# Semaphore layout for the row write-out, routing and gate hand-offs of the two-layer hybrid block

A Trainium2 kernel in raw Bass, reviewed for correctness before it was run.

## The reference

~~~python
import numpy as np
import jax
import jax.numpy as jnp
def _softmax(x, axis=-1):
    return jax.nn.softmax(x, axis=axis)
def _gelu(x):
    return jax.nn.gelu(x, approximate=True)
def _silu(x):
    return jax.nn.silu(x)
def _sigmoid(x):
    return jax.nn.sigmoid(x)
def _layernorm(x, axis=-1, eps=1e-05):
    m = jnp.mean(x, axis=axis, keepdims=True)
    v = jnp.var(x, axis=axis, keepdims=True)
    return (x - m) / jnp.sqrt(v + eps)
def _scatter_add(tgt, idx, src, axis=0):
    return tgt.at[idx].add(src)
def _segment_sum(src, seg, n):
    return jax.ops.segment_sum(src, seg, n)
kernel_name = 'mk_hybrid_d1_jaxref_r8_04bc92'
def setup_inputs(seed: int=0):
    np.random.seed(seed)
    _w = jnp.asarray
    def _L0_attn_a_setup():
        import jax, jax.numpy as jnp
        import numpy as np
        from jax import lax
        def _phi(x):
            return jax.nn.elu(x) + 1.0
        key = jax.random.key(seed)
        ks = jax.random.split(key, 5)
        B, T, D, H = (8, 512, 128, 64)
        x = jax.random.normal(ks[0], (B, T, D), dtype=jnp.float32)
        W_q = jax.random.normal(ks[1], (D, H), dtype=jnp.float32) * (1.0 / np.sqrt(D))
        W_k = jax.random.normal(ks[2], (D, H), dtype=jnp.float32) * (1.0 / np.sqrt(D))
        W_v = jax.random.normal(ks[3], (D, H), dtype=jnp.float32) * (1.0 / np.sqrt(D))
        W_o = jax.random.normal(ks[4], (H, D), dtype=jnp.float32) * (1.0 / np.sqrt(H))
        return {'x': x, 'W_q': W_q, 'W_k': W_k, 'W_v': W_v, 'W_o': W_o}
    _L0_attn_a_in = _L0_attn_a_setup()
    def _L0_attn_b_setup():
        import jax, jax.numpy as jnp
        import numpy as np
        from jax import lax
        B, S, H = (8, 512, 128)
        key = jax.random.key(seed)
        ks = jax.random.split(key, 9)
        x = jax.random.normal(ks[0], (B, S, H), dtype=jnp.float32)
        time_decay = jax.random.normal(ks[1], (H,), dtype=jnp.float32) * 0.01
        time_mix_k = jnp.ones((H,), dtype=jnp.float32) * 0.5
        time_mix_v = jnp.ones((H,), dtype=jnp.float32) * 0.5
        time_mix_r = jnp.ones((H,), dtype=jnp.float32) * 0.5
        sc = 1.0 / np.sqrt(H)
        Wk = jax.random.uniform(ks[2], (H, H), jnp.float32, -sc, sc)
        Wv = jax.random.uniform(ks[3], (H, H), jnp.float32, -sc, sc)
        Wr = jax.random.uniform(ks[4], (H, H), jnp.float32, -sc, sc)
        Wo = jax.random.uniform(ks[5], (H, H), jnp.float32, -sc, sc)
        return {'x': x, 'time_decay': time_decay, 'time_mix_k': time_mix_k, 'time_mix_v': time_mix_v, 'time_mix_r': time_mix_r, 'Wk': Wk, 'Wv': Wv, 'Wr': Wr, 'Wo': Wo}
    _L0_attn_b_in = _L0_attn_b_setup()
    def _L0_ffn_setup():
        import jax, jax.numpy as jnp
        import numpy as np
        D_MODEL = 128
        D_FF = 512
        N_EXPERTS = 8
        INIT_SCALE = 0.1
        def _trunc_normal(key, shape, std):
            return std * jax.random.truncated_normal(key, -2.0, 2.0, shape, dtype=jnp.float32)
        key = jax.random.key(seed)
        ks = jax.random.split(key, 5)
        x = jax.random.normal(ks[0], (4, 128, D_MODEL), dtype=jnp.float32)
        router_W = _trunc_normal(ks[1], (D_MODEL, N_EXPERTS), INIT_SCALE / np.sqrt(D_MODEL))
        router_b = jnp.zeros((N_EXPERTS,), dtype=jnp.float32)
        W1 = _trunc_normal(ks[2], (N_EXPERTS, D_MODEL, D_FF), INIT_SCALE / np.sqrt(D_MODEL))
        b1 = jnp.zeros((N_EXPERTS, D_FF), dtype=jnp.float32)
        W2 = _trunc_normal(ks[3], (N_EXPERTS, D_FF, D_MODEL), INIT_SCALE / np.sqrt(D_FF))
        b2 = jnp.zeros((N_EXPERTS, D_MODEL), dtype=jnp.float32)
        return {'x': x, 'router_W': router_W, 'router_b': router_b, 'W1': W1, 'b1': b1, 'W2': W2, 'b2': b2}
    _L0_ffn_in = _L0_ffn_setup()
    _d = {'L0_attn_a_x': _L0_attn_a_in['x'], 'L0_attn_a_W_q': _L0_attn_a_in['W_q'], 'L0_attn_a_W_k': _L0_attn_a_in['W_k'], 'L0_attn_a_W_v': _L0_attn_a_in['W_v'], 'L0_attn_a_W_o': _L0_attn_a_in['W_o'], 'L0_attn_b_time_decay': _L0_attn_b_in['time_decay'], 'L0_attn_b_time_mix_k': _L0_attn_b_in['time_mix_k'], 'L0_attn_b_time_mix_v': _L0_attn_b_in['time_mix_v'], 'L0_attn_b_time_mix_r': _L0_attn_b_in['time_mix_r'], 'L0_attn_b_Wk': _L0_attn_b_in['Wk'], 'L0_attn_b_Wv': _L0_attn_b_in['Wv'], 'L0_attn_b_Wr': _L0_attn_b_in['Wr'], 'L0_attn_b_Wo': _L0_attn_b_in['Wo'], 'L0_ffn_router_W': _L0_ffn_in['router_W'], 'L0_ffn_router_b': _L0_ffn_in['router_b'], 'L0_ffn_W1': _L0_ffn_in['W1'], 'L0_ffn_b1': _L0_ffn_in['b1'], 'L0_ffn_W2': _L0_ffn_in['W2'], 'L0_ffn_b2': _L0_ffn_in['b2']}
    _x0 = _d['L0_attn_a_x']
    _d['L0_attn_a_x'] = jax.random.normal(jax.random.fold_in(jax.random.key(seed), 1), (4, 1024, 128), dtype=_x0.dtype)
    del _x0
    return _d
def reference(L0_attn_a_x, L0_attn_a_W_q, L0_attn_a_W_k, L0_attn_a_W_v, L0_attn_a_W_o, L0_attn_b_time_decay, L0_attn_b_time_mix_k, L0_attn_b_time_mix_v, L0_attn_b_time_mix_r, L0_attn_b_Wk, L0_attn_b_Wv, L0_attn_b_Wr, L0_attn_b_Wo, L0_ffn_router_W, L0_ffn_router_b, L0_ffn_W1, L0_ffn_b1, L0_ffn_W2, L0_ffn_b2):
    def _L0_attn_a_ref(x, W_q, W_k, W_v, W_o):
        import jax, jax.numpy as jnp
        import numpy as np
        from jax import lax
        def _phi(x):
            return jax.nn.elu(x) + 1.0
        B, T, D = x.shape
        H = W_q.shape[1]
        q = _phi(jnp.einsum('btd,dh->bth', x, W_q))
        k = _phi(jnp.einsum('btd,dh->bth', x, W_k))
        v = jnp.einsum('btd,dh->bth', x, W_v)
        qT = jnp.swapaxes(q, 0, 1)
        kT = jnp.swapaxes(k, 0, 1)
        vT = jnp.swapaxes(v, 0, 1)
        S0 = jnp.zeros((B, H, H), dtype=x.dtype)
        z0 = jnp.zeros((B, H), dtype=x.dtype)
        def step(carry, inp):
            S, z = carry
            q_t, k_t, v_t = inp
            S = S + k_t[:, :, None] * v_t[:, None, :]
            z = z + k_t
            o_t = jnp.einsum('bij,bj->bi', S, q_t)
            denom = jnp.maximum(jnp.sum(z * q_t, axis=-1, keepdims=True), 1e-06)
            return ((S, z), o_t / denom)
        (_, _), oT = lax.scan(step, (S0, z0), (qT, kT, vT))
        o = jnp.swapaxes(oT, 0, 1)
        return jnp.einsum('bth,hd->btd', o, W_o)
    def _L0_attn_b_ref(x, time_decay, time_mix_k, time_mix_v, time_mix_r, Wk, Wv, Wr, Wo):
        import jax, jax.numpy as jnp
        import numpy as np
        from jax import lax
        B, S, H = (8, 512, 128)
        d = jnp.exp(-jnp.exp(time_decay))
        b, s, h = x.shape
        def step(state, xt):
            new_state = xt + state * d
            return (new_state, state)
        init = jnp.zeros((b, h), dtype=x.dtype)
        _, prev = lax.scan(step, init, jnp.swapaxes(x, 0, 1))
        prev = jnp.swapaxes(prev, 0, 1)
        k_in = x * time_mix_k + prev * (1.0 - time_mix_k)
        v_in = x * time_mix_v + prev * (1.0 - time_mix_v)
        r_in = x * time_mix_r + prev * (1.0 - time_mix_r)
        _k = jnp.einsum('bsh,oh->bso', k_in, Wk)
        v = jnp.einsum('bsh,oh->bso', v_in, Wv)
        r = jax.nn.sigmoid(jnp.einsum('bsh,oh->bso', r_in, Wr))
        out = r * jnp.einsum('bsh,oh->bso', v, Wo)
        return out
    def _L0_ffn_ref(x, router_W, router_b, W1, b1, W2, b2):
        import jax, jax.numpy as jnp
        import numpy as np
        D_MODEL = 128
        D_FF = 512
        N_EXPERTS = 8
        INIT_SCALE = 0.1
        def _trunc_normal(key, shape, std):
            return std * jax.random.truncated_normal(key, -2.0, 2.0, shape, dtype=jnp.float32)
        logits = jnp.einsum('bsd,de->bse', x.astype(jnp.float32), router_W) + router_b
        probs = jax.nn.softmax(logits, axis=-1)
        top1 = jnp.argmax(probs, axis=-1)
        mask = jax.nn.one_hot(top1, N_EXPERTS, dtype=x.dtype)
        gates = mask * probs.astype(x.dtype)
        h = jax.nn.relu(jnp.einsum('bsd,edf->besf', x, W1) + b1[:, None, :])
        y = jnp.einsum('besf,efd->besd', h, W2) + b2[:, None, :]
        out = jnp.einsum('bse,besd->bsd', gates, y)
        return out
    x = L0_attn_a_x
    x = x + _L0_attn_a_ref(_layernorm(x, axis=-1), L0_attn_a_W_q, L0_attn_a_W_k, L0_attn_a_W_v, L0_attn_a_W_o)
    x = x + _L0_ffn_ref(_layernorm(x, axis=-1), L0_ffn_router_W, L0_ffn_router_b, L0_ffn_W1, L0_ffn_b1, L0_ffn_W2, L0_ffn_b2)
    x = x + _L0_attn_b_ref(_layernorm(x, axis=-1), L0_attn_b_time_decay, L0_attn_b_time_mix_k, L0_attn_b_time_mix_v, L0_attn_b_time_mix_r, L0_attn_b_Wk, L0_attn_b_Wv, L0_attn_b_Wr, L0_attn_b_Wo)
    x = x + _L0_ffn_ref(_layernorm(x, axis=-1), L0_ffn_router_W, L0_ffn_router_b, L0_ffn_W1, L0_ffn_b1, L0_ffn_W2, L0_ffn_b2)
    return x
_drawn_inputs = setup_inputs
def setup_inputs(seed=0):
    import zlib
    import numpy as np
    out = dict(_drawn_inputs(seed))
    spreads = {'L0_attn_b_time_mix_k': (0.5, 0.2),
     'L0_attn_b_time_mix_v': (0.5, 0.6),
     'L0_attn_b_time_mix_r': (0.5, 0.6),
     'L0_ffn_router_b': (0.0, 0.279),
     'L0_ffn_b1': (0.0, 0.8),
     'L0_ffn_b2': (0.0, 0.276)}
    factors = {'L0_attn_a_W_q': 6.012,
     'L0_attn_a_W_k': 5.62,
     'L0_attn_a_W_v': 3.245,
     'L0_attn_a_W_o': 3.477,
     'L0_attn_b_time_decay': 64.0,
     'L0_ffn_W1': 8.0,
     'L0_ffn_W2': 8.0}
    for name, (base, spread) in spreads.items():
        noise = np.random.default_rng([zlib.crc32(name.encode()), seed]).standard_normal(out[name].shape)
        drawn = base * np.exp(spread * noise) if base else spread * noise
        out[name] = jnp.asarray(drawn.astype(out[name].dtype))
    for name, factor in factors.items():
        out[name] = (out[name] * factor).astype(out[name].dtype)
    return out
~~~

## The kernel before

This version failed with a semaphore race:

~~~text
SemaphoreRace: Pool (I-892) waits for semaphore $176 s_rows00 >= 32, which can be met by SP (I-132) (incremented it to 16), SP (I-137) (incremented it to 32) and also by SP (I-137) (incremented it to 32), SP (I-132) (incremented it to 48): on hardware the wait may pass after either.
~~~

Parts that the change does not touch are left out, as marked.

~~~python
from contextlib import ExitStack
import concourse.bass as bass
from concourse import mybir
ALU = mybir.AluOpType
ACT = mybir.ActivationFunctionType
F32 = mybir.dt.float32
BF16 = mybir.dt.bfloat16
I32 = mybir.dt.int32
AX_X = mybir.AxisListType.X
P = 128
GT = 4
EPS = 1e-5
ROUND = 12582912.0
NB = 3
ND = 6
def after(eng, sem, n):
    if not isinstance(n, int) or n > 0:
        eng.wait_ge(sem, n)
def hybrid_block(nc, x, w_q, w_k, w_v, w_o, time_decay, mix_v, mix_r, rw_v, rw_r, rw_o,
                 router_w, router_b, w1, b1, w2, b2, out):
    B, T, D = x.shape
    H = w_q.shape[1]
    E, _, DF = w1.shape
    assert D == P and 2 * H == P
    TOK = B * T
    NT = TOK // P
    NG = NT // GT
    GPB = T // P // GT
    assert GPB == 2 and NG == 2 * B
    C = DF // P
    ST = NT + E - 1
    UN = 6
    assert ST % UN >= 2 and UN % ND == 0 and UN % NB == 0
    GW = GT * P
    YC = P + 1
    xt = x.rearrange("b t d -> (b t) d").rearrange("(n p) d -> p n d", p=P)
    rows_dram = [nc.dram_tensor(f"rows{l}", [TOK, 2 * D], F32).ap() for l in range(2)]
    x_mid = nc.dram_tensor("x_mid", [TOK, D], F32).ap()
    x_new = [x_mid, out.rearrange("b t d -> (b t) d")]
    with ExitStack() as ctx:
        def sb(name, shape, dt=F32):
            return ctx.enter_context(nc.sbuf_tensor(name, shape, dt))
        def sem(name):
            return ctx.enter_context(nc.semaphore(name))
        bank = [ctx.enter_context(nc.psum_tensor(f"bank{i}", [P, 512], F32)) for i in range(8)]
        LG_BANK = (3, 6)
# ... lines 47 to 76 left out
        w2s = sb("w2s", [P, E, C, D])
        xres = sb("xres", [P, NT, D])
        stats = sb("stats", [P, 2, GT, 6])
        mv = sb("mv", [P, 2, GT, 2])
# ... lines 81 to 99 left out
        tm = sb("tm", [P, GT, D])
        lg = sb("lg", [P, NT, E])
        mx = sb("mx", [P, NT])
        ld = sb("ld", [P, NT, E])
        le = sb("le", [P, NT, E])
        sm = sb("sm", [P, NT])
# ... lines 106 to 132 left out
        gsum = sb("gsum", [P, 2, ST])
        gslot = sb("gslot", [P, ST])
        xs = [sb(f"xs{b}", [P, 2 * D]) for b in range(ND)]
        xsT = [sb(f"xsT{b}", [P, P]) for b in range(NB)]
        w1s = [sb(f"w1s{b}", [P, DF]) for b in range(ND)]
        hT = [sb(f"hT{b}", [P, C, P]) for b in range(NB)]
        ys = [sb(f"ys{b}", [P, D]) for b in range(ND)]
        s_const = sem("s_const")
        s_memset = sem("s_memset")
        s_settled = sem("s_settled")
        s_zeroed = sem("s_zeroed")
        s_wattn = sem("s_wattn")
        s_wmix = sem("s_wmix")
        s_router = sem("s_router")
        s_b1 = sem("s_b1")
        s_w2 = sem("s_w2")
        s_decay = sem("s_decay")
        s_setup_pe = sem("s_setup_pe")
        s_setup_dve = sem("s_setup_dve")
        s_x_in = [[sem(f"s_x_in{l}{p}") for p in range(2)] for l in range(2)]
        NORM = "stats aggr ln rstd nmr xn xT xTe x2T x2Te logits lgs st2 ag2 ln2 rs2 xn2 xnew "
        AS = {n: sem(f"a_{n}") for n in (NORM + "vkp qp relk relq v phik phi z zq kvT kv scores am upd "
                                         "state o oe y dmax rden").split()}
        BS = {n: sem(f"b_{n}") for n in (NORM + "scan mix sig vm").split()}
        s_rows = [[sem(f"s_rows{l}{p}") for p in range(2)] for l in range(2)]
        s_route = [sem(f"s_route{l}") for l in range(2)]
        s_sub = [sem(f"s_sub{l}") for l in range(2)]
        s_lexp = [sem(f"s_lexp{l}") for l in range(2)]
        s_oh = [sem(f"s_oh{l}") for l in range(2)]
        s_count = [sem(f"s_count{l}") for l in range(2)]
        s_etab = [sem(f"s_etab{l}") for l in range(2)]
        s_onehots = [sem(f"s_onehots{l}") for l in range(2)]
        s_inv = [sem(f"s_inv{l}") for l in range(2)]
        s_idx = [sem(f"s_idx{l}") for l in range(2)]
        s_gates = [sem(f"s_gates{l}") for l in range(2)]
        s_gslot = [sem(f"s_gslot{l}") for l in range(2)]
        s_gat = [[sem(f"s_gat{l}_{b}") for b in range(ND)] for l in range(2)]
        s_w1 = [[sem(f"s_w1{l}_{b}") for b in range(ND)] for l in range(2)]
        s_sct = [[sem(f"s_sct{l}_{b}") for b in range(ND)] for l in range(2)]
        s_xsT = [sem(f"s_xsT{l}") for l in range(2)]
        s_xsTe = [sem(f"s_xsTe{l}") for l in range(2)]
        s_hA = [sem(f"s_hA{l}") for l in range(2)]
        s_hD = [sem(f"s_hD{l}") for l in range(2)]
        s_rA = [sem(f"s_rA{l}") for l in range(2)]
        s_rD = [sem(f"s_rD{l}") for l in range(2)]
        s_ye = [sem(f"s_ye{l}") for l in range(2)]
        s_pre = [sem(f"s_pre{l}") for l in range(2)]
        s_ys = [sem(f"s_ys{l}") for l in range(2)]
        def settle(eng, n):
            if not isinstance(n, int):
                eng.sem_inc(s_settled, 1)
        def tiles(g, n=GT):
            return bass.ds(g * GT, n)
        def slots(eng, slot):
            for k in range(3):
                slot(k // 2, k % 2)
            with eng.Fori(0, (NG - 4) // 2) as u:
                slot(u + 1, 1)
                slot(u + 2, 0)
            for k in range(NG - 1, NG + 2):
                slot(k // 2, k % 2)
        def live(m, p, back):
            q = (p - back) % 2
            mm = m + (p - back - q) // 2
            return None if isinstance(mm, int) and not 0 <= mm < NG // 2 else (mm, q)
        def slot_tiles(eng, step):
            for i in range(UN):
# ... lines 200 to 211 left out
        def _(sp):
            def load_x(l, m, p):
                after(sp, s_x_in[l][p], 16 * m)
                src = (xt, x_mid.rearrange("(n p) d -> p n d", p=P))[l]
                sp.dma_start(xres[:, tiles(2 * m + p), :], src[:, tiles(2 * m + p), :]).then_inc(s_x_in[l][p], 16)
            for l in range(2):
                S = (AS, BS)[l]
                load_x(l, 0, 0)
                load_x(l, 0, 1)
                if l == 0:
                    sp.dma_start(rtw[:], router_w).then_inc(s_router, 16)
                    sp.dma_start(rtb[:], router_b.rearrange("(o e) -> o e", o=1).to_broadcast([P, E])
                                 ).then_inc(s_router, 16)
                with sp.Fori(1, NG // 2) as m:
                    load_x(l, m, 0)
                    load_x(l, m, 1)
                if l == 0:
                    sp.dma_start(b1n[:], b1.rearrange("e (c f) -> (e c) f", c=C)).then_inc(s_b1, 16)
                    sp.dma_start(b2b[:].rearrange("p e d -> p (e d)"),
                                 b2.rearrange("e d -> (e d)").rearrange("(o n) -> o n", o=1).to_broadcast([P, E * D])
                                 ).then_inc(s_w2, 16)
                    for e in range(E):
                        sp.dma_start(w2s[:, e], w2[e].rearrange("(c f) d -> f c d", c=C)).then_inc(s_w2, 16)
                rows = rows_dram[l].rearrange("(n p) (w d) -> p n w d", p=P, w=2)
                def rows_out(m, p):
                    g = 2 * m + p
                    sp.wait_ge(S["xnew"], g + 1)
                    settle(sp, g)
                    sp.dma_start(rows[:, tiles(g), 1, :], xres[:, tiles(g), :]).then_inc(s_rows[l][p], 16)
                    sp.wait_ge(S["xn2"], g + 1)
                    settle(sp, g)
                    sp.dma_start(rows[:, tiles(g), 0, :], xn[1][p][:]).then_inc(s_rows[l][p], 16)
                with sp.Fori(0, NG // 2) as m:
                    rows_out(m, 0)
                    rows_out(m, 1)
                sp.wait_ge(s_etab[l], 1)
                def load_w1(i, r, n):
                    after(sp, s_hD[l], i - ND + 1)
                    e = sp.value_load(etab[0:1, bass.ds(i, 1)], min_val=0, max_val=E - 1)
                    sp.dma_start(w1s[r % ND][:], w1[bass.ds(e, 1)].rearrange("o d f -> (o d) f")
                                 ).then_inc(s_w1[l][r % ND], 16)
                slot_tiles(sp, load_w1)
                for b in range(ND):
                    sp.wait_ge(s_sct[l][b], 16 * len(range(b, ST, ND)))
        @block.gpsimd
        def _(pool):
            nc.gpsimd.memset(ident[:], 0.0)
            nc.gpsimd.memset(causal[:], 1.0)
            nc.gpsimd.memset(before[:], 1.0)
            nc.gpsimd.memset(neg_half[:], -0.5)
            nc.gpsimd.memset(ones_col[:], 1.0)
            nc.gpsimd.memset(ones_bf[:], 1.0).then_inc(s_memset, 1)
            pool.wait_ge(s_memset, 1)
            nc.gpsimd.affine_select(out=ident[:], in_=ident[:], compare_op=ALU.not_equal, fill=1.0, base=0,
                                    pattern=[[-1, P]], channel_multiplier=1)
            nc.gpsimd.affine_select(out=causal[:], in_=causal[:], compare_op=ALU.is_ge, fill=0.0, base=0,
                                    pattern=[[1, P]], channel_multiplier=-1)
            nc.gpsimd.affine_select(out=before[:], in_=before[:], compare_op=ALU.is_gt, fill=0.0, base=0,
                                    pattern=[[1, P]], channel_multiplier=-1).then_inc(s_const, 1)
            def rstd1(S, m, p):
                g = 2 * m + p
                pool.wait_ge(S["ln"], g + 1)
                after(pool, S["xn"], g - 1)
                nc.gpsimd.tensor_tensor(rstd[:, 0, p], veps[:, 0, p], neg_half[:], ALU.pow).then_inc(S["rstd"], 1)
                pool.wait_ge(S["rstd"], g + 1)
                nc.gpsimd.tensor_tensor(nmr[:, p], nmean[:, 0, p], rstd[:, 0, p], ALU.mult).then_inc(S["nmr"], 1)
            def norm2(l, S, m, p):
                g = 2 * m + p
                pool.wait_ge(S["ln2"], g + 1)
                nc.gpsimd.tensor_tensor(rstd[:, 1, p], veps[:, 1, p], neg_half[:], ALU.pow).then_inc(S["rs2"], 1)
                pool.wait_ge(S["rs2"], g + 1)
                after(pool, S["x2T"], g - 1)
                after(pool, s_rows[l][p], 32 * m)
                for j in range(GT):
                    last = nc.gpsimd.tensor_scalar(xn[1][p][:, j], xres[:, g * GT + j], nmean[:, 1, p, j:j + 1],
                                                   rstd[:, 1, p, j:j + 1], ALU.add, ALU.mult)
                last.then_inc(S["xn2"], 1)
            def z_dot_q(k, p):
                pool.wait_ge(AS["z"], k + 1)
                pool.wait_ge(AS["phi"], k + 1)
                after(pool, AS["y"], k - 1)
                nc.gpsimd.tensor_tensor(op[p][0:H, :], zT[p][:], qT[p][:], ALU.mult).then_inc(AS["zq"], 1)
            for l in range(2):
                S = (AS, BS)[l]
                rstd1(S, 0, 0)
                for k in range(NG + 2):
                    nxt, old = live(k // 2, k % 2, -1), live(k // 2, k % 2, 2)
                    if old:
                        norm2(l, S, *old)
                    if nxt:
                        rstd1(S, *nxt)
                    if l == 0 and k < NG:
                        z_dot_q(k, k % 2)
                if l == 0:
                    nc.gpsimd.iota(rev8[:], pattern=[[-1, E]], base=E, channel_multiplier=0,
                                   allow_small_or_imprecise_dtypes=True)
                    nc.gpsimd.iota(iota_p[:], pattern=[[1, P]], base=0, channel_multiplier=0,
                                   allow_small_or_imprecise_dtypes=True)
                    nc.gpsimd.iota(part1[:], pattern=[[0, 1]], base=1, channel_multiplier=1,
                                   allow_small_or_imprecise_dtypes=True)
                    nc.gpsimd.iota(tile_base[:], pattern=[[P, NT], [0, ST]], base=0, channel_multiplier=0,
                                   allow_small_or_imprecise_dtypes=True)
                    nc.gpsimd.iota(spare[:], pattern=[[P, ST]], base=TOK + 1, channel_multiplier=1,
                                   allow_small_or_imprecise_dtypes=True)
                    nc.gpsimd.memset(restart[:], 1.0).then_inc(s_memset, 1)
                    pool.wait_ge(s_memset, 2)
                    nc.gpsimd.memset(restart[:, :, 0:1], 0.0).then_inc(s_const, 1)
                for p in range(2):
                    pool.wait_ge(s_rows[l][p], 32 * (NG // 2))
                pool.wait_ge(s_idx[l], 1)
                def gather(i):
                    after(pool, s_ys[l], i - ND + 1)
                    pool.indirect_dma_start(xs[i % ND][:], None, rows_dram[l],
                                            bass.IndirectOffsetOnAxis(ap=gidx[:, i:i + 1], axis=0)
                                            ).then_inc(s_gat[l][i % ND], 16)
                def scatter(i):
                    pool.wait_ge(s_ys[l], i + 1)
                    pool.indirect_dma_start(x_new[l], bass.IndirectOffsetOnAxis(ap=sidx[:, i:i + 1], axis=0),
                                            ys[i % ND][:], None, bounds_check=TOK - 1, oob_is_err=False
                                            ).then_inc(s_sct[l][i % ND], 16)
                for i in range(ND):
                    gather(i)
                for i in range(ST):
                    scatter(i)
                    if i + ND < ST:
                        gather(i + ND)
        @block.scalar
        def _(act):
            act.dma_start(wvk[:, 0:H], w_v).then_inc(s_wattn, 16)
            act.dma_start(wvk[:, H:2 * H], w_k).then_inc(s_wattn, 16)
            act.dma_start(wq[:], w_q).then_inc(s_wattn, 16)
            act.wait_ge(s_zeroed, 1)
            act.dma_start(wox[H:P, 0:D], w_o).then_inc(s_wattn, 16)
            act.dma_start(rwv[:], rw_v).then_inc(s_wmix, 16)
# ... lines 346 to 358 left out
            def norm1(S, m, p):
# ... lines 360 to 363 left out
                for j in range(GT):
                    src = xres[:, bass.ds(g * GT + j, 1), :].rearrange("p o d -> p (o d)")
                    last = nc.scalar.activation(xn[0][p][:, j], src, ACT.Identity, bias=nmr[:, p, j:j + 1],
                                                scale=rstd[:, 0, p, j:j + 1])
# ... lines 368 to 391 left out
                    evac_x2T(AS, *live(m, p, 2))
                if live(m, p, -1):
                    norm1(AS, *live(m, p, -1))
            def mix_slot(m, p):
                k = 2 * m + p
                if live(m, p, 0):
                    evac_xT(BS, m, p, xnT[p], (BS["mix"], k - 1))
                if live(m, p, -1):
                    norm1(BS, *live(m, p, -1))
                if live(m, p, 2):
                    evac_x2T(BS, *live(m, p, 2))
                if live(m, p, 0):
                    act.wait_ge(BS["mix"], k + 1)
                    after(act, BS["vm"], k)
                    for i in range(2):
                        src = bank[(1, 4)[p] + i][:].rearrange("t (j w d) -> t j w d", j=2, w=2)[:, :, 1]
                        last = nc.scalar.activation(sg[:, 2 * i:2 * i + 2], src, ACT.Sigmoid)
                    last.then_inc(BS["sig"], 1)
            act.wait_ge(s_wmix, 16 * 6)
            nc.scalar.activation(edec[:], vec[:, 0:1], ACT.Exp).then_inc(s_decay, 1)
            act.wait_ge(s_decay, 1)
            nc.scalar.activation(decay[:], edec[:], ACT.Exp, scale=-1.0).then_inc(s_decay, 1)
            for l in range(2):
                norm1((AS, BS)[l], 0, 0)
                slots(act, (attn_slot, mix_slot)[l])
                act.wait_ge(s_sub[l], 1)
                nc.scalar.activation(le[:], ld[:], ACT.Exp).then_inc(s_lexp[l], 1)
                act.wait_ge(s_etab[l], 1)
                if l == 0:
                    act.wait_ge(s_setup_dve, 2)
                def evac_xs(i, r, n):
                    act.wait_ge(s_xsT[l], i + 1)
                    after(act, s_hD[l], i - NB + 1)
                    nc.scalar.copy(xsT[r % NB][:], bank[r % 2][:, 0:P]).then_inc(s_xsTe[l], 1)
                def relu(i, r, n):
                    e = act.value_load(etab[0:1, bass.ds(i, 1)], min_val=0, max_val=E - 1)
                    act.wait_ge(s_hA[l], i + 1)
                    after(act, s_ye[l], i - NB + 1)
                    for c in range(C // 2):
                        last = nc.scalar.activation(hT[r % NB][:, c], bank[2 + r % 2][:, c * P:(c + 1) * P], ACT.Relu,
                                                    bias=b1T[:, bass.ds(e * C + c, 1)])
                    last.then_inc(s_rA[l], 1)
                def step(*at):
                    if ahead(*at, 2):
                        evac_xs(*ahead(*at, 2))
                    if ahead(*at, 1):
                        relu(*ahead(*at, 1))
                evac_xs(0, 0, 0)
                evac_xs(1, 1, 0)
                relu(0, 0, 0)
                slot_tiles(act, step)
        @block.vector
        def _(dve):
            def tile_of(g, j):
                return xres[:, bass.ds(g * GT + j, 1), :].rearrange("p o d -> p (o d)")
            def moments(S, w, names, m, p, normed):
                st, ag, ln = names
# ... lines 449 to 465 left out
            def logits_out(S, m, p):
                g = 2 * m + p
                dve.wait_ge(S["logits"], g + 1)
                nc.vector.tensor_tensor(lg[:, tiles(g), :],
                                        bank[LG_BANK[S is BS]][:, 0:GT * E].rearrange("p (j e) -> p j e", j=GT),
                                        rtb[:].unsqueeze(1).to_broadcast([P, GT, E]), ALU.add).then_inc(S["lgs"], 1)
# ... lines 472 to 527 left out
            def mix_slot(m, p):
# ... lines 529 to 541 left out
                if back:
                    mm, q = back
                    dve.wait_ge(BS["sig"], k)
                    after(dve, BS["xnew"], k - 1)
                    for i in range(2):
                        val = bank[(1, 4)[q] + i][:].rearrange("t (j w d) -> t j w d", j=2, w=2)[:, :, 0]
                        last = nc.vector.tensor_tensor(tm[:, 2 * i:2 * i + 2], sg[:, 2 * i:2 * i + 2], val, ALU.mult)
                    last.then_inc(BS["vm"], 1)
                    dve.wait_ge(BS["vm"], k)
                    nc.vector.tensor_tensor(xres[:, tiles(k - 1), :], xres[:, tiles(k - 1), :], tm[:], ALU.add
                                            ).then_inc(BS["xnew"], 1)
                    dve.wait_ge(BS["xnew"], k)
                    moments(BS, 1, ("st2", "ag2", "ln2"), mm, q, "xn2")
                if live(m, p, 2):
                    logits_out(BS, *live(m, p, 2))
            def route(l):
                n = [0]
                def step(ins):
                    n[0] += 1
                    ins.then_inc(s_route[l], 1)
                    dve.wait_ge(s_route[l], n[0])
                def per_tile(a, k=E):
                    return a.unsqueeze(2).to_broadcast([P, NT, k])
                dve.wait_ge((AS, BS)[l]["lgs"], NG)
                dve.wait_ge(s_const, 2)
                step(nc.vector.tensor_reduce(mx[:], lg[:], AX_X, ALU.max))
                nc.vector.tensor_tensor(ld[:], lg[:], per_tile(mx[:]), ALU.subtract).then_inc(s_sub[l], 1)
                dve.wait_ge(s_sub[l], 1)
                step(nc.vector.scalar_tensor_tensor(out=rv[:], in0=ld[:], scalar=0.0,
                                                    in1=rev8[:].unsqueeze(1).to_broadcast([P, NT, E]),
                                                    op0=ALU.is_equal, op1=ALU.mult))
                step(nc.vector.tensor_reduce(top[:], rv[:], AX_X, ALU.max))
                nc.vector.tensor_tensor(oh[:], rev8[:].unsqueeze(1).to_broadcast([P, NT, E]), per_tile(top[:]),
                                        ALU.is_equal).then_inc(s_oh[l], 1)
                dve.wait_ge(s_lexp[l], 1)
                step(nc.vector.tensor_reduce(sm[:], le[:], AX_X, ALU.add))
                nc.vector.reciprocal(gate[:], sm[:])
                dve.wait_ge(s_count[l], 1)
                step(nc.vector.tensor_copy(tot[:], bank[2][:, 0:NT * E].rearrange("p (t e) -> p e t", e=E)))
                step(nc.vector.tensor_tensor_scan(cum[:].rearrange("p e t -> p (e t)"),
                                                  restart[:].rearrange("p e t -> p (e t)"),
                                                  tot[:].rearrange("p e t -> p (e t)"), 0.0, ALU.mult, ALU.add))
                nc.vector.tensor_tensor(exc[:], cum[:], tot[:], ALU.subtract)
                step(nc.vector.tensor_scalar(etiles[:, 0], cum[:, :, NT - 1], 1.0 / P, (P - 1) / 2 / P, ALU.mult, ALU.add))
                step(nc.vector.tensor_scalar(etiles[:, 1], etiles[:, 0], ROUND, -ROUND, ALU.add, ALU.add))
                step(nc.vector.tensor_tensor_scan(etiles[:, 2], ones_col[:, 0:1].to_broadcast([P, E]), etiles[:, 1],
                                                  0.0, ALU.mult, ALU.add))
                step(nc.vector.tensor_tensor(ebase[:], etiles[:, 2], etiles[:, 1], ALU.subtract))
                step(nc.vector.tensor_tensor(ecmp[:], iota_p[0:1, 0:ST].unsqueeze(2).to_broadcast([1, ST, E]),
                                             etiles[0:1, 2].unsqueeze(1).to_broadcast([1, ST, E]), ALU.is_ge))
                step(nc.vector.tensor_reduce(ecnt[:], ecmp[:], AX_X, ALU.add))
                nc.vector.tensor_scalar(etab[0:1, 0:ST], ecnt[:], float(E - 1), None, ALU.min).then_inc(s_etab[l], 1)
                step(nc.vector.scalar_tensor_tensor(out=slot_e[:], in0=ebase[:].unsqueeze(2).to_broadcast([P, E, NT]),
# ... lines 595 to 603 left out
                step(nc.vector.tensor_tensor(hi1h[:], iota_p[:, 0:ST].unsqueeze(1).to_broadcast([P, NT, ST]),
                                             per_tile(hi[:, 1], ST), ALU.is_equal))
                nc.vector.tensor_scalar(hid[:, :, 0], hi1h[:], part1[:, 0:1], None, ALU.mult)
                nc.vector.tensor_tensor(hid[:, :, 1], hi1h[:], tile_base[:], ALU.mult).then_inc(s_onehots[l], 1)
                for q in range(4):
                    t = slice(NT // 4 * q, NT // 4 * (q + 1))
                    nc.vector.tensor_tensor(lo1h[:, t], iota_p[:].unsqueeze(1).to_broadcast([P, NT // 4, P]),
                                            lo[:, t].unsqueeze(2).to_broadcast([P, NT // 4, P]), ALU.is_equal
                                            ).then_inc(s_onehots[l], 1)
                dve.wait_ge(s_inv[l], 1)
                step(nc.vector.tensor_copy(ivh[:], bank[4][:, 0:ST]))
                step(nc.vector.tensor_tensor(iv[:], bank[4][:, ST:2 * ST], ivh[:], ALU.add))
                nc.vector.tensor_scalar(gidx[:], iv[:], -1.0, 0.0, ALU.add, ALU.max)
                step(nc.vector.scalar_tensor_tensor(out=ivz[:], in0=iv[:], scalar=0.0, in1=spare[:],
                                                    op0=ALU.is_equal, op1=ALU.mult))
                nc.vector.scalar_tensor_tensor(out=sidx[:], in0=iv[:], scalar=-1.0, in1=ivz[:],
                                               op0=ALU.add, op1=ALU.add).then_inc(s_idx[l], 1)
            def gates(l):
                for w in range(3):
                    whole = gate if w == 0 else grest[:, w - 1]
                    nc.vector.tensor_copy(gpart[:, w], whole[:]).then_inc(s_gates[l], 1)
                    dve.wait_ge(s_gates[l], 2 * w + 1)
                    if w < 2:
                        nc.vector.tensor_tensor(grest[:, w], whole[:], gpart[:, w], ALU.subtract
                                                ).then_inc(s_gates[l], 1)
                        dve.wait_ge(s_gates[l], 2 * w + 2)
                for w in range(3):
                    last = nc.vector.tensor_tensor(hig[:, :, w], hi1h[:],
                                                   gpart[:, w].unsqueeze(2).to_broadcast([P, NT, ST]), ALU.mult)
                last.then_inc(s_gates[l], 1)
            def gates_out(l):
                dve.wait_ge(s_gslot[l], 1)
                nc.vector.tensor_copy(gsum[:, 0], bank[3][:, 0:ST]).then_inc(s_gates[l], 1)
                dve.wait_ge(s_gates[l], 7)
                nc.vector.tensor_tensor(gsum[:, 1], bank[3][:, ST:2 * ST], gsum[:, 0], ALU.add).then_inc(s_gates[l], 1)
                dve.wait_ge(s_gates[l], 8)
                nc.vector.tensor_tensor(gslot[:], bank[3][:, 2 * ST:3 * ST], gsum[:, 1], ALU.add
                                        ).then_inc(s_gates[l], 1)
            def mix_weights():
                nc.vector.tensor_copy(b1T[:], bank[7][:, 2 * P:2 * P + E * C])
                nc.vector.tensor_scalar(mix_c[:], vec[:, 1:3], -1.0, 1.0, ALU.mult, ALU.add).then_inc(s_setup_dve, 1)
                dve.wait_ge(s_setup_pe, 2)
                dve.wait_ge(s_setup_dve, 2)
                for w in range(2):
                    src = (bank[6][:, 0:P], bank[7][:, P:2 * P])[w]
                    nc.vector.tensor_scalar(wx[:, w], src, vec[:, 1 + w:2 + w], None, ALU.mult)
                    last = nc.vector.tensor_scalar(wp[:, w], src, mix_c[:, w:w + 1], None, ALU.mult)
                last.then_inc(s_setup_dve, 1)
            def experts(l):
                def expert(i):
                    return dve.value_load(etab[0:1, bass.ds(i, 1)], min_val=0, max_val=E - 1)
                def relu(i, r, n):
                    e = expert(i)
                    dve.wait_ge(s_hD[l], i + 1)
                    after(dve, s_ye[l], i - NB + 1)
                    for c in range(C // 2, C):
                        last = nc.vector.tensor_scalar(hT[r % NB][:, c], bank[4 + r % 2][:, (c - C // 2) * P:(c - C // 2 + 1) * P],
# ... lines 661 to 688 left out
                gates_out(l)
                dve.wait_ge(s_gates[l], 9)
                dve.wait_ge(s_w2, 16 * (1 + E))
                relu(0, 0, 0)
# ... lines 693 to 707 left out
        def _(pe):
# ... lines 709 to 715 left out
            def transpose_x2(S, m, p):
                g = 2 * m + p
                pe.wait_ge(S["xn2"], g + 1)
                pe.wait_ge(S["xTe"], min(g + 3, NG) if isinstance(g, int) else g + 3)
                for j in range(GT):
                    last = nc.tensor.transpose(bank[0][:, j * P:(j + 1) * P], xn[1][p][:, j], ident[:])
                last.then_inc(S["x2T"], 1)
            def logits(S, m, p):
# ... lines 724 to 726 left out
                if S is AS:
                    pe.wait_ge(S["kv"], min(g + 3, NG) if isinstance(g, int) else g + 3)
                for j in range(GT):
                    last = nc.tensor.matmul(bank[LG_BANK[S is BS]][:, E * j:E * (j + 1)], xn2T[:, j * P:(j + 1) * P],
# ... lines 731 to 804 left out
                    pe.wait_ge(BS["xTe"], k + 1)
                    after(pe, BS["vm"], k - 1)
                    for j in range(GT):
                        t = slice(j * P, (j + 1) * P)
                        o = bank[(1, 4)[p] + j // 2][:, 2 * P * (j % 2):2 * P * (j % 2 + 1)]
                        nc.tensor.matmul(o, xnT[p][:, t], wx[:].rearrange("p w d -> p (w d)"), start=True, stop=False)
                        last = nc.tensor.matmul(o, sc[p][:, t], wp[:].rearrange("p w d -> p (w d)"),
                                                start=False, stop=True)
                    last.then_inc(BS["mix"], 1)
            def setup_transposes():
                pe.wait_ge(s_wmix, 16 * 6)
                pe.wait_ge(s_b1, 16)
                pe.wait_ge(AS["xnew"], NG)
                nc.tensor.transpose(bank[7][:, 0:P], rwo[:], ident[:])
                nc.tensor.transpose(bank[7][:, P:2 * P], rwr[:], ident[:])
                nc.tensor.transpose(bank[7][:, 2 * P:2 * P + E * C], b1n[:], ident[0:E * C, 0:E * C]
                                    ).then_inc(s_setup_pe, 1)
            def setup_product():
                pe.wait_ge(s_setup_dve, 1)
                nc.tensor.matmul(bank[6][:, 0:P], rwv[:], rwoT[:], start=True, stop=True).then_inc(s_setup_pe, 1)
            def gates(l):
                pe.wait_ge(s_gates[l], 6)
                for t in range(NT):
                    last = nc.tensor.matmul(bank[3][:, 0:3 * ST], lo1h[:, t], hig[:, t].rearrange("p w s -> p (w s)"),
                                            start=(t == 0), stop=(t == NT - 1))
                last.then_inc(s_gslot[l], 1)
            def route(l):
                pe.wait_ge(s_oh[l], 1)
                ohf = oh[:].rearrange("p t e -> p (t e)")
                nc.tensor.matmul(bank[1][:, 0:NT * E], before[:], ohf, start=True, stop=True)
                nc.tensor.matmul(bank[2][:, 0:NT * E], ones_bf[:], ohf, start=True, stop=True).then_inc(s_count[l], 1)
                for t in range(NT):
                    if t % (NT // 4) == 0:
                        pe.wait_ge(s_onehots[l], 2 + t // (NT // 4))
                    last = nc.tensor.matmul(bank[4][:, 0:2 * ST], lo1h[:, t], hid[:, t].rearrange("p w s -> p (w s)"),
                                            start=(t == 0), stop=(t == NT - 1))
                last.then_inc(s_inv[l], 1)
            def experts(l):
                def turn(i, r, n):
                    pe.wait_ge(s_gat[l][r % ND], 16 * (n + 1))
                    after(pe, s_xsTe[l], i - 1)
                    nc.tensor.transpose(bank[r % 2][:, 0:P], xs[r % ND][:, 0:D], ident[:]).then_inc(s_xsT[l], 1)
                def first(i, r, n):
                    pe.wait_ge(s_xsTe[l], i + 1)
                    pe.wait_ge(s_w1[l][r % ND], 16 * (n + 1))
                    for half, ready, used in ((0, s_hA[l], s_rA[l]), (1, s_hD[l], s_rD[l])):
                        after(pe, used, i - 1)
                        for c in range(C // 2):
                            f = (half * (C // 2) + c) * P
                            mm = nc.tensor.matmul(bank[2 + 2 * half + r % 2][:, c * P:(c + 1) * P],
                                                  w1s[r % ND][:, f:f + P], xsT[r % NB][:], start=True, stop=True)
                        mm.then_inc(ready, 1)
                def second(i, r, n):
                    e = pe.value_load(etab[0:1, bass.ds(i, 1)], min_val=0, max_val=E - 1)
                    pe.wait_ge(s_rA[l], i + 1)
                    pe.wait_ge(s_rD[l], i + 1)
                    after(pe, s_ys[l], i - 1)
                    for c in range(C):
                        mm = nc.tensor.matmul(bank[6 + r % 2][:, 0:P], hT[r % NB][:, c],
                                              w2s[:, bass.ds(e, 1), c, :].rearrange("p o d -> p (o d)"),
                                              start=(c == 0), stop=(c == C - 1))
                    mm.then_inc(s_ye[l], 1)
                def step(*at):
                    if ahead(*at, 2):
                        turn(*ahead(*at, 2))
                    if ahead(*at, 1):
                        first(*ahead(*at, 1))
                    second(*at)
                pe.wait_ge(s_etab[l], 1)
                if l == 0:
                    setup_product()
                gates(l)
                if l == 0:
                    pe.wait_ge(s_setup_dve, 3)
                    pe.wait_ge(s_w2, 16 * (1 + E))
                turn(0, 0, 0)
                turn(1, 1, 0)
                first(0, 0, 0)
                slot_tiles(pe, step)
            pe.wait_ge(s_const, 1)
            pe.wait_ge(s_wattn, 64)
            pe.wait_ge(s_zeroed, 2)
            pe.wait_ge(s_router, 32)
            slots(pe, attn_slot)
            setup_transposes()
            route(0)
            experts(0)
            slots(pe, mix_slot)
            route(1)
            experts(1)
_INS = ['L0_attn_a_x', 'L0_attn_a_W_q', 'L0_attn_a_W_k', 'L0_attn_a_W_v', 'L0_attn_a_W_o',
        'L0_attn_b_time_decay', 'L0_attn_b_time_mix_v', 'L0_attn_b_time_mix_r',
        'L0_attn_b_Wv', 'L0_attn_b_Wr', 'L0_attn_b_Wo',
        'L0_ffn_router_W', 'L0_ffn_router_b', 'L0_ffn_W1', 'L0_ffn_b1', 'L0_ffn_W2', 'L0_ffn_b2']
def kernel(**inputs):
    import numpy as _np
    import concourse.bacc as _bacc
    from concourse import mybir as _mybir
    from concourse.bass_utils import run_bass_kernel_spmd as _run
    nc = _bacc.Bacc("TRN2", target_bir_lowering=False, num_devices=1)
    arrays, args = {}, []
    for name in _INS:
        a = _np.ascontiguousarray(inputs[name])
        arrays[f"in_{name}"] = a
        args.append(nc.dram_tensor(f"in_{name}", a.shape, _mybir.dt.from_np(a.dtype), kind="ExternalInput").ap())
    out = nc.dram_tensor("out", inputs['L0_attn_a_x'].shape, _mybir.dt.float32, kind="ExternalOutput").ap()
# ... lines 911 to 914 left out
~~~

## The change

The kernel writes each token group's residual and normalised rows to DRAM, then routes, gathers, runs the experts and scatters. This version gives the residual-row DMAs their own semaphore, `s_xrows`, so that `s_rows` counts only the normalised-row DMAs and each of its waits has one meaning. To stay within the semaphore budget it folds `s_sub` into `s_route` and `s_gslot` into `s_inv`. The tensor engine also waits for the gate sums to leave bank 3 before the first expert matmuls.

~~~diff
--- before.py
+++ after.py
@@ -154,19 +154,18 @@
         AS = {n: sem(f"a_{n}") for n in (NORM + "vkp qp relk relq v phik phi z zq kvT kv scores am upd "
                                          "state o oe y dmax rden").split()}
         BS = {n: sem(f"b_{n}") for n in (NORM + "scan mix sig vm").split()}
         s_rows = [[sem(f"s_rows{l}{p}") for p in range(2)] for l in range(2)]
+        s_xrows = [sem(f"s_xrows{l}") for l in range(2)]
         s_route = [sem(f"s_route{l}") for l in range(2)]
-        s_sub = [sem(f"s_sub{l}") for l in range(2)]
         s_lexp = [sem(f"s_lexp{l}") for l in range(2)]
         s_oh = [sem(f"s_oh{l}") for l in range(2)]
         s_count = [sem(f"s_count{l}") for l in range(2)]
         s_etab = [sem(f"s_etab{l}") for l in range(2)]
         s_onehots = [sem(f"s_onehots{l}") for l in range(2)]
         s_inv = [sem(f"s_inv{l}") for l in range(2)]
         s_idx = [sem(f"s_idx{l}") for l in range(2)]
         s_gates = [sem(f"s_gates{l}") for l in range(2)]
-        s_gslot = [sem(f"s_gslot{l}") for l in range(2)]
         s_gat = [[sem(f"s_gat{l}_{b}") for b in range(ND)] for l in range(2)]
         s_w1 = [[sem(f"s_w1{l}_{b}") for b in range(ND)] for l in range(2)]
         s_sct = [[sem(f"s_sct{l}_{b}") for b in range(ND)] for l in range(2)]
         s_xsT = [sem(f"s_xsT{l}") for l in range(2)]
@@ -236,9 +235,9 @@
                 def rows_out(m, p):
                     g = 2 * m + p
                     sp.wait_ge(S["xnew"], g + 1)
                     settle(sp, g)
-                    sp.dma_start(rows[:, tiles(g), 1, :], xres[:, tiles(g), :]).then_inc(s_rows[l][p], 16)
+                    sp.dma_start(rows[:, tiles(g), 1, :], xres[:, tiles(g), :]).then_inc(s_xrows[l], 16)
                     sp.wait_ge(S["xn2"], g + 1)
                     settle(sp, g)
                     sp.dma_start(rows[:, tiles(g), 0, :], xn[1][p][:]).then_inc(s_rows[l][p], 16)
                 with sp.Fori(0, NG // 2) as m:
@@ -280,9 +279,9 @@
                 pool.wait_ge(S["ln2"], g + 1)
                 nc.gpsimd.tensor_tensor(rstd[:, 1, p], veps[:, 1, p], neg_half[:], ALU.pow).then_inc(S["rs2"], 1)
                 pool.wait_ge(S["rs2"], g + 1)
                 after(pool, S["x2T"], g - 1)
-                after(pool, s_rows[l][p], 32 * m)
+                after(pool, s_rows[l][p], 16 * m)
                 for j in range(GT):
                     last = nc.gpsimd.tensor_scalar(xn[1][p][:, j], xres[:, g * GT + j], nmean[:, 1, p, j:j + 1],
                                                    rstd[:, 1, p, j:j + 1], ALU.add, ALU.mult)
                 last.then_inc(S["xn2"], 1)
@@ -316,9 +315,10 @@
                     nc.gpsimd.memset(restart[:], 1.0).then_inc(s_memset, 1)
                     pool.wait_ge(s_memset, 2)
                     nc.gpsimd.memset(restart[:, :, 0:1], 0.0).then_inc(s_const, 1)
                 for p in range(2):
-                    pool.wait_ge(s_rows[l][p], 32 * (NG // 2))
+                    pool.wait_ge(s_rows[l][p], 16 * (NG // 2))
+                pool.wait_ge(s_xrows[l], 16 * NG)
                 pool.wait_ge(s_idx[l], 1)
                 def gather(i):
                     after(pool, s_ys[l], i - ND + 1)
                     pool.indirect_dma_start(xs[i % ND][:], None, rows_dram[l],
@@ -413,9 +413,9 @@
             nc.scalar.activation(decay[:], edec[:], ACT.Exp, scale=-1.0).then_inc(s_decay, 1)
             for l in range(2):
                 norm1((AS, BS)[l], 0, 0)
                 slots(act, (attn_slot, mix_slot)[l])
-                act.wait_ge(s_sub[l], 1)
+                act.wait_ge(s_route[l], 2)
                 nc.scalar.activation(le[:], ld[:], ACT.Exp).then_inc(s_lexp[l], 1)
                 act.wait_ge(s_etab[l], 1)
                 if l == 0:
                     act.wait_ge(s_setup_dve, 2)
@@ -564,10 +564,9 @@
                     return a.unsqueeze(2).to_broadcast([P, NT, k])
                 dve.wait_ge((AS, BS)[l]["lgs"], NG)
                 dve.wait_ge(s_const, 2)
                 step(nc.vector.tensor_reduce(mx[:], lg[:], AX_X, ALU.max))
-                nc.vector.tensor_tensor(ld[:], lg[:], per_tile(mx[:]), ALU.subtract).then_inc(s_sub[l], 1)
-                dve.wait_ge(s_sub[l], 1)
+                step(nc.vector.tensor_tensor(ld[:], lg[:], per_tile(mx[:]), ALU.subtract))
                 step(nc.vector.scalar_tensor_tensor(out=rv[:], in0=ld[:], scalar=0.0,
                                                     in1=rev8[:].unsqueeze(1).to_broadcast([P, NT, E]),
                                                     op0=ALU.is_equal, op1=ALU.mult))
                 step(nc.vector.tensor_reduce(top[:], rv[:], AX_X, ALU.max))
@@ -631,9 +630,9 @@
                     last = nc.vector.tensor_tensor(hig[:, :, w], hi1h[:],
                                                    gpart[:, w].unsqueeze(2).to_broadcast([P, NT, ST]), ALU.mult)
                 last.then_inc(s_gates[l], 1)
             def gates_out(l):
-                dve.wait_ge(s_gslot[l], 1)
+                dve.wait_ge(s_inv[l], 2)
                 nc.vector.tensor_copy(gsum[:, 0], bank[3][:, 0:ST]).then_inc(s_gates[l], 1)
                 dve.wait_ge(s_gates[l], 7)
                 nc.vector.tensor_tensor(gsum[:, 1], bank[3][:, ST:2 * ST], gsum[:, 0], ALU.add).then_inc(s_gates[l], 1)
                 dve.wait_ge(s_gates[l], 8)
@@ -826,9 +825,9 @@
                 pe.wait_ge(s_gates[l], 6)
                 for t in range(NT):
                     last = nc.tensor.matmul(bank[3][:, 0:3 * ST], lo1h[:, t], hig[:, t].rearrange("p w s -> p (w s)"),
                                             start=(t == 0), stop=(t == NT - 1))
-                last.then_inc(s_gslot[l], 1)
+                last.then_inc(s_inv[l], 1)
             def route(l):
                 pe.wait_ge(s_oh[l], 1)
                 ohf = oh[:].rearrange("p t e -> p (t e)")
                 nc.tensor.matmul(bank[1][:, 0:NT * E], before[:], ohf, start=True, stop=True)
@@ -878,8 +877,9 @@
                     pe.wait_ge(s_setup_dve, 3)
                     pe.wait_ge(s_w2, 16 * (1 + E))
                 turn(0, 0, 0)
                 turn(1, 1, 0)
+                pe.wait_ge(s_gates[l], 9)
                 first(0, 0, 0)
                 slot_tiles(pe, step)
             pe.wait_ge(s_const, 1)
             pe.wait_ge(s_wattn, 64)
~~~

## The check

The check is the build for the chip, then a run in the instruction-level simulator with its race detector on. The run must end, and the outputs must be finite and agree with the reference within bounds. The ways it can end:

A. it passes
B. a data race: two accesses to the same memory (SBUF, PSUM or DRAM) that nothing orders, a PSUM bank conflict among them
C. a semaphore race: a wait that different increments can meet, or an increment or clear that is not ordered with a wait and can change what the wait sees
D. deadlock or hang: instructions wait on each other for ever, whether the build finds the cycle, the simulator stops, or the run times out
E. NaN or inf turns up in an output or on the way
F. wrong values: finite, but they differ from the reference by more than the check allows
G. a read of memory that was never written or still holds another tile's data, or an access out of bounds
H. the build refuses the kernel: no space, an operand or instruction that the hardware rules do not allow, or a check of the builder such as low-precision accumulation
I. the chip stops the program with an error

## The review, before the run

Sizes: TOK = 4096, NT = 32, NG = 8, E = 8, ST = 39, ND = 6, NB = 3, UN = 6.

**Row write-out.** The old fault was two DMAs in flight on one semaphore. The DMA page of the Trainium skill says that such a count does not tell which transfer landed.
- `s_rows[l][p]` is now raised only by the `xn[1][p]` DMA, four times per parity. Pool waits `16 * m` before it refills `xn[1][p]`. SP issues DMA m only after `S["xn2"]` reaches g + 1, which Pool raises after that wait. One transfer per semaphore is therefore in flight.
- The final wait, `16 * (NG // 2)` = 64, is the full total.
- `s_xrows[l]` may have several DMAs in flight. Its only wait is `16 * NG` = 128, and 8 DMAs of 16 give exactly that, so every one must land. `s_wattn` (64) is used the same way.
- `xres` is reloaded in layer 1 only after SP has waited for every `s_sct`. Those scatters follow Pool's `s_xrows` wait, so the residual-row DMAs have finished reading.

**`s_sub` into `s_route`.** `step` raises `s_route` once per instruction, and DVE waits for each. The first is `mx` and the second is `ld`, so ACT's `act.wait_ge(s_route[l], 2)` means that `ld` is written. Only DVE raises it, in order, and later steps cannot meet the wait early. `n[0]` renumbers DVE's own waits.

**`s_gslot` into `s_inv`.** PE raises it once in `route` and once in `gates`. PE's `gates` needs `s_gates` at 6, which DVE reaches after its `s_inv` ≥ 1 wait in `route`. Values 1 and 2 cannot be confused.

**Bank 3.** DVE reads the gate sums from bank 3 in `gates_out`. `first(1)` has r = 1, so its first half writes bank 3. There `after(pe, used, 0)` emits no wait. The new `pe.wait_ge(s_gates[l], 9)` closes this. The count is 5 copies and subtractions, 1 for `hig` and 3 in `gates_out`, which is 9.

**Deadlock through that wait.** `gates_out` needs `s_inv` = 2, which PE issues earlier in its own stream. DVE runs `gates_out` before `relu(0, 0, 0)`, so it does not depend on `first(0)`. For l = 0, `setup_product` precedes PE's `gates`, so `mix_weights` can finish.

**Semaphore budget.** The declarations add up to 154, against 156 before. The old message puts `s_rows00`, index 76, at $176, so 156 ended exactly at 255. The new set fits.

**Expert pipeline.**
- Banks 0/1, 2–5 and 6/7 alternate by parity. The guards `s_xsTe` ≥ i − 1, `s_rA`/`s_rD` ≥ i − 1 and `s_ys` ≥ i − 1 each cover tile i − 2.
- `xsT` and `hT` have three buffers, guarded at i − 2, which covers tile i − 3.
- `w1s` waits for `s_hD` ≥ i − 5 and `xs` waits for `s_ys` ≥ i − 5, so both cover tile i − 6. Their DMA semaphores are per slot.

**Layer change.** SP waits for 7 scatters on slots 0–2 and 6 on slots 3–5, 39 in all, before it loads `x_mid`. Reuse of `ys`, `gidx`, `sidx` and `etab` in layer 1 follows through `s_x_in`.

**Numerics and indices.** The `ROUND` trick gives 0, 1, 1 for counts 0, 1, 128. At most 32 + 7 = 39 slots are needed. Empty slots get `sidx` ≥ 4096, outside the bounds check. If the one-hot operands are bf16, 128·31 and partition + 1 are still exact, and the gate is carried in three parts.

**Least trusted.** The earlier stop was in layer 0's second normalisation, so the routing, expert and mix phases may not have been proved under the detector. The DVE expert step and the mix slots are partly hidden. An unordered PSUM bank access or another ambiguous wait there is the main risk; the visible lines show none.

Chances: A 58, B 13, C 10, D 5, E 2, F 6, G 2, H 3, I 1.

Forecast: A

## The result

The version passed the check.

## Why

**Row write-out.** The earlier run decides this place. Its message named a wait for `s_rows00 >= 32` and gave two sets of increments that could meet it.
- Each trip of `rows_out` raised that semaphore twice, first by the `xres` DMA and then by the `xn[1][p]` DMA. The increment to 48 is therefore the third, the `xres` DMA of the next trip.
- Its own wait was for `S["xnew"]`, and no printed line made SP wait for the transfer before it, so it could be in flight beside the previous `xn[1][p]` DMA. The count could reach 32 while that transfer was still reading the buffer Pool was about to refill.

Now only `sp.dma_start(rows[:, tiles(g), 0, :], xn[1][p][:]).then_inc(s_rows[l][p], 16)` raises `s_rows`. The next such DMA waits for `S["xn2"]`, which Pool raises only after `after(pool, s_rows[l][p], 16 * m)`. At most one transfer per semaphore is in flight, so 16·m has a single meaning.

Pool's refill no longer waits for the residual DMA, and need not, since `norm2` only reads `xres`. Keeping `32 * m` would have hung: with m = 1 the refill would need 32, while SP could give only 16 before that refill (not run).

**`s_xrows`.** Eight DMAs may overlap, but the only wait is `pool.wait_ge(s_xrows[l], 16 * NG)`. It asks for 128, the full total.

**Folded semaphores.** In the printed lines `s_route` is raised only by `step`, which makes DVE wait after each instruction passed to it. Its second increment is the `ld` subtraction, so ACT's wait for 2 means that `ld` is written. A wait for 1 would let ACT read `ld` too early (not run).

`s_inv` gets 1 from PE's `route` and 2 from PE's `gates`. The second comes later in PE's own order, behind a wait for `s_gates` ≥ 6. Leaving `gates_out` at 1 would let it read bank 3 before the gate product (not run).

**Bank 3.** `gates_out` reads bank 3, and `first` for tile 1 writes it, since 2 + 1 = 3. Its guards concern `s_xsTe`, `s_w1` and, through `after(pe, used, i - 1)`, a count of zero, which holds nothing back. In layer 1 no printed line but `pe.wait_ge(s_gates[l], 9)` orders the two. The count is 5 + 1 + 3 = 9.

The order also avoids a cycle. On PE, `gates` comes first, then the two `turn` calls, then this wait. On DVE, `gates_out` comes before `relu(0, 0, 0)`. PE's wait therefore needs only DVE work whose input PE has already issued. Placed ahead of PE's `gates`, the wait would deadlock: DVE would wait for `s_inv` = 2 from behind it (not run).

**Budget.** Index 76 at $176 puts the old 156 semaphores at 100 to 255, if numbering is consecutive. Adding two for `s_xrows` without the folding would have gone past 255; that refusal is not run.

**Not settled.** The earlier run's only printed message is the row race, so it does not show whether the old text would also have failed at bank 3. No run has the row fix without the new wait. For layer 0, the place of `mix_weights` in DVE's order is left out, so `pe.wait_ge(s_setup_dve, 3)` may or may not have covered bank 3 there.

## On a chip

The pass does not show how the chip's own rounding and activation tables affect the top-1 expert choice, where a close pair of logits could pick another expert; nothing shown measures this. The Trainium skill, on its page "PSUM — Partial Sum Buffer", says that a bank collision ends a run with an error status and can corrupt data, so the bank ordering matters there too, and no chip run is shown.

## The review in hindsight

The forecast was right. The step that decided it was counting, for each semaphore, which transfers can be in flight when a wait passes. The review found one `xn[1][p]` DMA at a time on `s_rows`, and a single full-total wait of 128 on `s_xrows`.

It also did not accept the new PE wait as decoration. It worked out that `first(1)` writes bank 3 with no effective guard, counted `s_gates` to 9, and checked that PE's `gates` precedes the wait.

There are two small gaps. It covered the residual DMA's reads only up to the layer 1 reload, and did not say that the shortened Pool wait is harmless because `norm2` never writes `xres`. It also did not ask whether layer 0's `s_setup_dve` wait already ordered bank 3, which the printed lines cannot answer. Neither changes the verdict.

## What to carry to other kernels

When DMAs that may overlap share a semaphore, an intermediate count does not say which has landed; the Trainium skill's page "DMA: Bandwidth & Descriptors" says to use one semaphore per in-flight slot. With a shared one, check that every wait on it can be met by only one set of increments, as a wait for the full total of all the DMAs that raise it is. When semaphores are merged to stay within a limit, show for each value which increment produces it and that a later increment cannot come first. After a semaphore race is fixed, read the later phases afresh, because a run that ended with that message need not have tested them.
